# A change to a kernel

A Trainium2 kernel in raw Bass. Each change is traced through the code before it is run; then its result is given, and at the end why.

## The inputs

From the reference program:

~~~python
kernel_name = 'mk_prb_d1_jaxref_r8_7d6433'
~~~

The reference program's inputs, by name, type and shape:

~~~text
L0_attn_x: float32 [8, 512, 128]
L0_attn_W_Q: float32 [128, 128]
L0_attn_W_K: float32 [128, 128]
L0_attn_W_V: float32 [128, 128]
L0_attn_W_O: float32 [128, 128]
L0_ffn_Wg: float32 [8, 128]
L0_ffn_W1: float32 [8, 352, 128]
L0_ffn_W2: float32 [8, 128, 352]
L0_ffn_W3: float32 [8, 352, 128]
~~~

## The kernel

This version passes the check below. Parts that the changes do not touch are left out, as marked.

~~~python
from contextlib import ExitStack
import concourse.bass as bass
from concourse import mybir
F32 = mybir.dt.float32
BF16 = mybir.dt.bfloat16
I32 = mybir.dt.int32
ALU = mybir.AluOpType
ACT = mybir.ActivationFunctionType
AX = mybir.AxisListType
P = 128
B, L, D = 8, 512, 128
H, HD = 16, 8
NT = L // P
TILES = B * NT
E, HID, TOPK = 8, 352, 2
EPS = 1e-5
G = 4
GROUPS = H // G
STEPS = GROUPS * NT
PAIRS = H // 2
TERMS = 6
ROWS = 2 * TERMS * HD
MROWS = 2 * 3
Q_TERMS = [0, 1, 2, 0, 1, 0]
K_TERMS = [0, 0, 0, 1, 1, 2]
CH = [(0, 128), (128, 128), (256, 96)]
XT = (TOPK * TILES * P + E * (P - 1)) // P
XT += -XT % 4
ROW = D + 1
USES = [
    (1, "A", "maxT", 1), (2, "A", "ctxT", -1), (3, "A", "ctxnT", -1), (4, "A", "out", -1),
# ... lines 32 to 35 left out
PER_BATCH = len(USES)
ROUTE = B - 3
USES.append((15, "A", "count", 0))
SENDS = 24
EXPERTS_AT = 8
def active(b, use):
    _, _, kind, rel = use
    if kind in ("maxT", "ctxT"):
        return 0 <= GROUPS * b + rel < GROUPS * B
    if kind == "count":
        return b == ROUTE
    return 0 <= b + rel < B
IDENTITY = 3
CONSTANTS = IDENTITY + 16
ORDER = {}
# ... lines 51 to 54 left out
def at(base, slope, d):
    return base + slope * d if not isinstance(d, int) else base + slope * d
def block_kernel(nc, x, w_q, w_k, w_v, w_o, w_g, w1, w2, w3, cos_t, sin_t, own_head, out):
    with ExitStack() as ctx:
        def sb(name, shape, dt=F32):
            return ctx.enter_context(nc.sbuf_tensor(name, shape, dt))
        def sem(name):
            return ctx.enter_context(nc.semaphore(name))
        ps = ctx.enter_context(nc.psum_tensor("ps", [P, 8, 512], F32))
# ... lines 64 to 75 left out
        ident = sb("ident", [P, P])
        ident_bf = sb("ident_bf", [P, P], BF16)
        w1_sb = sb("w1_sb", [P, E, HID])
        w3_sb = sb("w3_sb", [P, E, HID])
        w2_sb = sb("w2_sb", [P, E, 3, D])
        stats = sb("stats", [P, TILES, 6])
        mv = sb("mv", [P, TILES, 2])
        var, root, rstd = sb("var", [P, TILES]), sb("root", [P, TILES]), sb("rstd", [P, TILES])
        xn = sb("xn", [P, NT, D])
# ... lines 85 to 121 left out
        dest = sb("dest", [P, TILES], I32)
        before = sb("before", [P, P], BF16)
        ones_bf = sb("ones_bf", [P, P], BF16)
        blank = sb("blank", [P, 8, ROW])
        xt = [sb(f"xt{i}", [P, ROW]) for i in range(4)]
        xT = [xn[:, i, :] for i in range(2)]
        gate = [rest[:].rearrange("p k l -> p (k l)")[:, HID * i:HID * (i + 1)] for i in range(2)]
        flat = parts[:].rearrange("p k t l -> p (k t l)").bitcast(F32)
        hid = [flat[:, HID * i:HID * (i + 1)] for i in range(2)]
        hidT = [flat[:, 2 * HID + 3 * P * i:2 * HID + 3 * P * (i + 1)].rearrange("p (c n) -> p c n", c=3)
                for i in range(2)]
        y_sb = [v_stage[:, i, :] for i in range(4)]
        y_to = [sb(f"y_to{i}", [P, 1], I32) for i in range(4)]
        y_in = [a[:].rearrange("p k (t d) -> p k t d", t=NT) for a in (rope_a, rope_b)]
        slots = nc.dram_tensor("slots", (XT * P, ROW), F32).ap()
        results = nc.dram_tensor("results", (2 * TILES * P + 8 * P, D), F32).ap()
        q_dram = nc.dram_tensor("q_terms", (2, 2, TERMS, HD * H, L), BF16).ap()
        x_first, x_rest, w_loaded, ffn_w_loaded = sem("x_first"), sem("x_rest"), sem("w_loaded"), sem("ffn_w_loaded")
        consts = sem("consts")
# ... lines 141 to 152 left out
        slots_blank = sem("slots_blank")
        r_shift, r_exp, r_chosen, routed = sem("r_shift"), sem("r_exp"), sem("r_chosen"), sem("routed")
        first_sent, second_sent, dest_moved = sem("first_sent"), sem("second_sent"), sem("dest_moved")
        xt_loaded = [sem(f"xt_loaded{i}") for i in range(4)]
        y_sent = [sem(f"y_sent{i}") for i in range(4)]
        xT_made, xT_copied, up_done = sem("xT_made"), sem("xT_copied"), sem("up_done")
        gate_made, hid_made = sem("gate_made"), sem("hid_made")
        hT_made, hidT_copied, y_made, y_copied = sem("hT_made"), sem("hidT_copied"), sem("y_made"), sem("y_copied")
        y_loaded = [sem(f"y_loaded{i}") for i in range(2)]
# ... lines 162 to 165 left out
        out_dram = out.rearrange("b (t p) d -> b p t d", p=P)
        def wait(eng, semaphore, value):
            if not isinstance(value, int):
                value = eng.to_reg(value)
                eng.wait_ge(x_first, 16)
            eng.wait_ge(semaphore, value)
        def use_no(b, kind, rel, d):
            return at(ORDER[(b, kind, rel)], PER_BATCH, d)
        def uses(b, s, slot):
            return [u for u in USES if u[0] == s and u[1] == slot and active(b, u)]
        def pipeline(eng, step, experts):
            for b in (-2, -1):
                for s in range(STEPS):
                    step(b, s, 0)
            for s in range(5):
                step(0, s, 0)
            with eng.Fori(0, (ROUTE - 1) // 2) as it:
                for u in (0, 1):
                    for s in range(5, STEPS):
                        step(u, s, it * 2)
                    for s in range(5):
                        step(u + 1, s, it * 2)
            for b in range(ROUTE - 1, B):
                for s in range(5 if b == ROUTE - 1 else 0, STEPS):
                    step(b, s, 0)
                    if (b, s) == (B - 1, EXPERTS_AT):
                        experts()
            for s in range(5):
                step(B, s, 0)
        def expert_loop(eng, tile, drain):
            for j in range(4):
                tile(j, 0)
            with eng.Fori(1, XT // 4) as it:
                for j in range(4):
                    tile(j, it * 4)
            drain()
        @block.sync
        def _(sp):
            sp.dma_start(x_sb[:, 0:NT, :], x_dram[0]).then_inc(x_first, 16)
# ... lines 205 to 211 left out
            def step(b, s, d):
                par = (b + 1) % 2
                if s == 0 and 0 <= b + 1 < B:
                    wait(sp, parts_made, at(b + 2, 1, d))
                    if b + 1 >= 1:
                        wait(sp, stacks_loaded, at(4 * 16 * (b + 1), 64, d))
                    for qk, terms in enumerate((Q_TERMS, K_TERMS)):
                        for t, part in enumerate(terms):
                            sp.dma_start(q_dram[par, qk, t], parts[:, qk, part, :]).then_inc(terms_written, 16)
                if s == 2 and 0 <= b + 1 < B:
                    wait(sp, terms_written, at(2 * TERMS * 16 * (b + 2), 2 * TERMS * 16, d))
                    if b == -1:
                        sp.wait_ge(zeros_made, 2)
                    if b + 1 >= 2:
                        wait(sp, scores_made, at(4 * STEPS * b, 4 * STEPS, d))
                    for qk in (0, 1):
                        for hh in (0, 1):
                            r0 = hh * TERMS * HD
                            src = q_dram[par, qk].rearrange("t (d p two) l -> two (t d) p l", two=2, d=HD)[hh]
                            dst = q_st[par][r0:r0 + TERMS * HD, :, :] if qk == 0 else \
                                k_st[par][r0:r0 + TERMS * HD, hh:H:2, :]
                            sp.dma_start(dst, src).then_inc(stacks_loaded, 16)
                for u in USES:
                    if u[0] == s and u[2] == "maxT" and active(b, u):
                        grp, n = GROUPS * b + u[3], use_no(b, "maxT", u[3], d)
                        wait(sp, misc_emptied, n + 1)
                        pb = (b + u[3] // GROUPS) % 2
                        for pr in range(G // 2):
                            sp.dma_start(q_st[pb][ROWS:ROWS + MROWS, 2 * (u[3] % GROUPS) + pr, :],
                                         mrow[MROWS * pr:MROWS * (pr + 1), :]).then_inc(max_rows, 16)
                if (b, s) == (B - 1, EXPERTS_AT + 1):
                    for r in range(4):
                        wait(sp, y_sent[r], 16 * XT // 4)
                    load_results(0)
                    load_results(1)
                if (b, s) == (0, 3):
                    late_loads()
                c = STEPS * (b - B + 1) + s - EXPERTS_AT - 2
                if 0 <= c < B:
                    wait(sp, combined, c + 1)
                    if c + 2 < B:
                        load_results(c + 2)
                    if c < B - 1:
                        sp.dma_start(out_dram[c], x_sb[:, NT * c:NT * (c + 1), :]).then_inc(stored, 16)
            def late_loads():
                sp.wait_ge(consts, CONSTANTS)
                for j in range(0, XT, 8):
                    sp.dma_start(slots[j * P:(j + 8) * P].rearrange("(t p) n -> p t n", p=P), blank[:]
                                 ).then_inc(slots_blank, 16)
                sp.dma_start(w1_sb[:], w1).then_inc(ffn_w_loaded, 16)
                sp.dma_start(w3_sb[:], w3).then_inc(ffn_w_loaded, 16)
                for c, (h0, n) in enumerate(CH):
                    sp.dma_start(w2_sb[0:n, :, c, :], w2[h0:h0 + n]).then_inc(ffn_w_loaded, 16)
            def load_results(c):
                for k in (0, 1):
                    src = results[(k * TILES + NT * c) * P:(k * TILES + NT * (c + 1)) * P]
                    sp.dma_start(y_in[c % 2][:, k], src.rearrange("(t p) d -> p t d", p=P)
                                 ).then_inc(y_loaded[c % 2], 16)
            def experts():
                wait(sp, second_sent, 16 * TILES)
                def tile(j, d):
                    if not (isinstance(d, int) and j < 4):
                        wait(sp, xT_copied, d + (j - 3))
                    r = j % 4
                    sp.dma_start(xt[r][:], slots[bass.ds((d + j) * P, P), :]).then_inc(xt_loaded[r], 16)
                expert_loop(sp, tile, lambda: None)
            pipeline(sp, step, experts)
            wait(sp, misc_emptied, len(ORDER))
            c = B - 1
            sp.dma_start(out_dram[c], x_sb[:, NT * c:NT * (c + 1), :]).then_inc(stored, 16)
            sp.wait_ge(stored, 16 * B)
        @block.tensor
        def _(pe):
            pe.wait_ge(w_loaded, 7 * 16)
            pe.wait_ge(consts, IDENTITY)
            pe.wait_ge(rot_made, 1)
            def shared(b, u, d):
                kind, rel = u[2], u[3]
                n = use_no(b, kind, rel, d)
                if ORDER[(b, kind, rel)] > 0:
                    pe.wait_ge(misc_emptied, n)
                if kind == "maxT":
                    pe.wait_ge(max_split, at(GROUPS * b + rel + 1, GROUPS, d))
                    dst = ps_misc.bitcast(BF16)
                    for qb in range(NT):
                        last = nc.tensor.transpose(dst[0:3 * G, qb * P:(qb + 1) * P],
                                                   msplit[:, qb].rearrange("p g t -> p (g t)"), ident_bf[:])
                elif kind == "ctxT":
                    pe.wait_ge(ctx_copied, at(GROUPS * b + rel + 1, GROUPS, d))
                    for qb in range(NT):
                        last = nc.tensor.transpose(ps_misc[:, qb * P:(qb + 1) * P],
                                                   ctx_sb[:, qb * P:(qb + 1) * P], ident[:])
                elif kind == "ctxnT":
                    for qb in range(NT):
                        last = nc.tensor.transpose(ps_misc[:, qb * P:(qb + 1) * P], ctxn[:, qb, :], ident[:])
                elif kind == "out":
                    for qb in range(NT):
                        last = nc.tensor.matmul(ps_misc[:, qb * P:(qb + 1) * P], ctxnT[:, qb * P:(qb + 1) * P],
                                                woT[:], start=True, stop=True)
                elif kind == "xnT":
                    pe.wait_ge(xn_made, at(b + rel + 1, 1, d))
                    for t in range(NT):
                        last = nc.tensor.transpose(ps_misc[:, t * P:(t + 1) * P], xn[:, t, :], ident[:])
                elif kind == "count":
                    pe.wait_ge(r_chosen, 1)
                    m = r_mask[:].rearrange("p e t -> p (e t)")
                    nc.tensor.matmul(ps_misc[:, 0:E * TILES], before[:], m, start=True, stop=True)
                    last = nc.tensor.matmul(ps_misc[:, E * TILES:2 * E * TILES], ones_bf[:], m, start=True, stop=True)
                elif kind in ("v0", "v1"):
                    t0 = 2 * int(kind[1])
                    for t in (0, 1):
                        last = nc.tensor.matmul(ps_misc[:, t * (D + E):(t + 1) * (D + E)],
                                                xnT[:, (t0 + t) * P:(t0 + t + 1) * P], wvg[:], start=True, stop=True)
                else:
                    w = {"q": wqT, "qrot": wqr, "k": wkT, "krot": wkr}[kind]
                    last = nc.tensor.matmul(ps_misc[:], w[:], xnT[:], start=True, stop=True)
                last.then_inc(misc_filled, 1)
# ... lines 329 to 382 left out
                for u in uses(b, s, "B"):
                    shared(b, u, d)
            def experts():
                pe.wait_ge(ffn_w_loaded, 5 * 16)
                pe.wait_ge(routed, 1)
                pe.wait_ge(misc_emptied, ORDER[(B - 1, "ctxT", 0)] + 1)
                pe.wait_ge(probs_made, 4 * (STEPS * (B - 1) + EXPERTS_AT + 1))
                pe.wait_ge(max_found, 2 * STEPS * B)
                pe.wait_ge(ctx_copied, GROUPS * (B - 1) + 2)
                def expert_of(j, d):
                    ap = ex_i[0:1, j:j + 1] if isinstance(d, int) else ex_i[0:1, bass.ds(d + j, 1)]
                    return pe.value_load(ap, min_val=0, max_val=E - 1)
                def turn(j, d):
                    pe.wait_ge(xt_loaded[j % 4], 16 * (j // 4 + 1) if isinstance(d, int) else d * 4 + 16 * (j // 4 + 1))
                    if not (isinstance(d, int) and j < 1):
                        pe.wait_ge(xT_copied, d + j)
                    nc.tensor.transpose(ps[:, 7, 0:P], xt[j % 4][:, 0:D], ident[:]).then_inc(xT_made, 1)
                def up(j, d):
                    e = expert_of(j, d)
                    pe.wait_ge(xT_copied, d + (j + 1))
                    if not (isinstance(d, int) and j < 2):
                        pe.wait_ge(hid_made, d + (j - 1))
                    for k, w in enumerate((w1_sb, w3_sb)):
                        last = nc.tensor.matmul(ps[:, 2 * (j % 2) + k, 0:HID], xT[j % 2],
                                                w[:, bass.ds(e, 1), :].rearrange("p a n -> p (a n)"),
                                                start=True, stop=True)
                    last.then_inc(up_done, 1)
                def turn_hidden(j, d):
                    pe.wait_ge(hid_made, d + (j + 1))
                    if not (isinstance(d, int) and j < 2):
                        pe.wait_ge(hidT_copied, 2 * d + 2 * (j - 1))
                    for i, (h0, m) in enumerate(CH):
                        last = nc.tensor.transpose(ps[0:m, 4 + j % 2, i * P:(i + 1) * P], hid[j % 2][:, h0:h0 + m],
                                                   ident[:])
                    last.then_inc(hT_made, 1)
                def down(j, d):
                    e = expert_of(j, d)
                    pe.wait_ge(hidT_copied, 2 * d + 2 * (j + 1))
                    if not (isinstance(d, int) and j < 1):
                        pe.wait_ge(y_copied, d + j)
                    for i, (h0, m) in enumerate(CH):
                        last = nc.tensor.matmul(ps[:, 6, 0:D], hidT[j % 2][0:m, i, :],
                                                w2_sb[0:m, bass.ds(e, 1), i, :].rearrange("p a n -> p (a n)"),
                                                start=(i == 0), stop=(i == 2))
                    last.then_inc(y_made, 1)
                def tile(j, d):
                    up(j, d)
                    if not (isinstance(d, int) and j + d == XT - 1):
                        turn(j + 1, d)
                    if not (isinstance(d, int) and j < 2):
                        down(j - 2, d)
                    if not (isinstance(d, int) and j < 1):
                        turn_hidden(j - 1, d)
                turn(0, 0)
                for j in range(4):
                    tile(j, 0)
                with pe.Fori(1, XT // 4 - 1) as it:
                    for j in range(4):
                        tile(j, it * 4)
                for j in range(XT - 4, XT):
                    tile(j, 0)
                down(XT - 2, 0)
                turn_hidden(XT - 1, 0)
                down(XT - 1, 0)
                pe.wait_ge(y_copied, XT)
            pipeline(pe, step, experts)
        @block.scalar
        def _(act):
            def shared(b, u, d):
                kind, rel = u[2], u[3]
                if kind not in ("maxT", "ctxnT", "xnT", "v0", "v1"):
                    return
                n = use_no(b, kind, rel, d)
                act.wait_ge(misc_filled, n + 1)
                if kind == "maxT":
                    if GROUPS * b + rel >= 1:
                        act.wait_ge(max_rows, at(32 * (GROUPS * b + rel), 32 * GROUPS, d))
                    nc.scalar.copy(mrow[:], ps_misc.bitcast(BF16)[0:3 * G, 0:L]).then_inc(misc_emptied, 1)
                elif kind == "ctxnT":
                    nc.scalar.copy(ctxnT[:], ps_misc[:]).then_inc(misc_emptied, 1)
                elif kind == "xnT":
                    nc.scalar.copy(xnT[:], ps_misc[:]).then_inc(misc_emptied, 1)
                else:
                    t0 = 2 * int(kind[1])
                    if kind == "v0" and b + rel >= 1:
                        act.wait_ge(v_placed, at(b + rel, 1, d))
                    both = ps_misc[:, 0:2 * (D + E)].rearrange("p (t n) -> p t n", t=2)
                    nc.scalar.copy(v_stage[:, t0:t0 + 2, :], both[:, :, 0:D])
                    nc.scalar.copy(logits[:, :, bass.ds(at(NT * (b + rel) + t0, NT, d), 2)],
                                   both[:, :, D:D + E].rearrange("p t e -> p e t")).then_inc(misc_emptied, 1)
            def step(b, s, d):
                live = 0 <= b < B
                if b < 0 and s == 0:
                    t0, t1 = (0, NT) if b == -2 else (NT, TILES)
                    act.wait_ge(var_made, b + 3)
                    nc.scalar.activation(root[:, t0:t1], var[:, t0:t1], ACT.Sqrt).then_inc(root_made, 1)
                def exps(j0, j1):
                    for j in range(j0, j1):
                        n = 4 * (STEPS * b + s) + j
                        if j % 4 == 0 and n >= 8:
                            act.wait_ge(pv_done, at(n // 4 - 1, STEPS, d))
                        act.wait_ge(scores_made, at(n + 1, 4 * STEPS, d))
                        nc.scalar.activation(probs[:, n % 8, :], ps_s[:, j % 2, :], ACT.Exp,
                                             scale=float(HD) ** -0.5).then_inc(probs_made, 1)
                if live:
                    exps(0, 1)
                for u in USES:
                    if (u[0], u[1]) == (s - 1, "B") and active(b, u):
                        shared(b, u, d)
                n = STEPS * b + s - 1
                if n >= NT and n % NT == 0 and n // NT <= GROUPS * B and (b, s) != (B - 1, EXPERTS_AT + 1):
                    copy_context(n // NT - 1, b, d)
                if live:
                    exps(1, 4)
                for u in uses(b, s, "A"):
                    shared(b, u, d)
                if (b, s) == (B - 1, EXPERTS_AT):
                    copy_context(GROUPS * b + 1, b, d)
                if (b, s) == (ROUTE, 11):
                    act.wait_ge(r_shift, 1)
                    nc.scalar.activation(r_e[:], r_s[:], ACT.Exp).then_inc(r_exp, 1)
            def copy_context(grp, b, d):
                act.wait_ge(pv_done, at(NT * (grp + 1), STEPS, d))
                if grp >= 1:
                    act.wait_ge(misc_filled, ctx_use(grp - 1, b, d) + 1)
                nc.scalar.copy(ctx_sb[:], ps_ctx[:]).then_inc(ctx_copied, 1)
            def ctx_use(grp, b, d):
                for (bb, kind, rel), n in ORDER.items():
                    if kind == "ctxT" and GROUPS * bb + rel == grp:
                        return at(n, PER_BATCH, d)
            def experts():
                def back(j, d):
                    act.wait_ge(hT_made, d + (j + 1))
                    if not (isinstance(d, int) and j < 2):
                        act.wait_ge(y_made, d + (j - 1))
                    nc.scalar.copy(hidT[j % 2][:, 0:2, :],
                                   ps[:, 4 + j % 2, 0:2 * P].rearrange("p (c n) -> p c n", c=2))
                    nc.scalar.copy(hidT[j % 2][0:CH[2][1], 2, :],
                                   ps[0:CH[2][1], 4 + j % 2, 2 * P:3 * P]).then_inc(hidT_copied, 2)
                def tile(j, d):
                    act.wait_ge(up_done, d + (j + 1))
                    if not (isinstance(d, int) and j < 2):
                        act.wait_ge(hid_made, d + (j - 1))
                    nc.scalar.activation(gate[j % 2], ps[:, 2 * (j % 2), 0:HID], ACT.Silu).then_inc(gate_made, 1)
                    if not (isinstance(d, int) and j < 1):
                        back(j - 1, d)
                expert_loop(act, tile, lambda: back(XT - 1, 0))
            pipeline(act, step, experts)
        @block.vector
        def _(dve):
            count = [0]
            def link(ins, per=None):
                ins.then_inc(dve_seq, 1)
                return ins
# ... lines 537 to 549 left out
            PER = GROUPS
# ... lines 551 to 584 left out
            def shared(b, u, d):
                kind, rel = u[2], u[3]
                if kind in ("maxT", "ctxnT", "xnT", "v0", "v1"):
                    return
                n = use_no(b, kind, rel, d)
                dve.wait_ge(misc_filled, n + 1)
                if kind == "ctxT":
                    g = (GROUPS + rel) % GROUPS
                    t4 = ps_misc.rearrange("p (q j c) -> p q j c", q=NT, j=G)
                    link(nc.vector.reciprocal(ctx_r[:], t4[:, :, :, HD]))
                    dve.wait_ge(dve_seq, at(seq_at[("ctx", b, rel)] + 1, PER, d))
                    nc.vector.tensor_tensor(
                        ctxn[:, :, g * G * HD:(g + 1) * G * HD].rearrange("p q (j c) -> p q j c", j=G),
                        t4[:, :, :, 0:HD], ctx_r[:].rearrange("p q (j one) -> p q j one", one=1).to_broadcast(
                            [P, NT, G, HD]), ALU.mult).then_inc(misc_emptied, 1)
                elif kind == "out":
                    sl = x_sb[:, bass.ds(at(NT * (b + rel), NT, d), NT), :]
                    if b + rel == B - 1:
                        dve.wait_ge(combined, B)
                    nc.vector.tensor_tensor(sl, ps_misc.rearrange("p (t n) -> p t n", t=NT), sl,
                                            ALU.add).then_inc(misc_emptied, 1)
                elif kind == "count":
                    place()
                else:
                    if kind == "q" and b + rel >= 1:
                        dve.wait_ge(parts_made, at(b + rel, 1, d))
                    dst = (rope_a if kind in "qk" else rope_b)[:, 0 if kind[0] == "q" else 1, :]
                    nc.vector.tensor_tensor(dst, ps_misc[:], (cos_sb if kind in "qk" else sin_sb)[:],
                                            ALU.mult).then_inc(misc_emptied, 1)
            def step(b, s, d):
                g, kb = s // NT, s % NT
                grp = GROUPS * b + g + 2
                def reduce(half):
                    m = 2 * (NT * grp + kb) + half
                    dve.wait_ge(max_scores, at(m + 1, 2 * STEPS, d))
                    nc.vector.tensor_reduce(negm[:, g % 2, 2 * half:2 * half + 2, kb],
                                            ps_m[:, 2 * half:2 * half + 2, :], axis=AX.X, op=ALU.max,
                                            negate=True).then_inc(max_found, 1)
                if 0 <= grp < GROUPS * B:
                    if kb == 0 and grp >= 2:
                        dve.wait_ge(max_split, at(grp - 1, GROUPS, d))
                    reduce(0)
                if s == 5 and 0 <= b + 2 < B:
                    layer_norm(b, d)
                for u in uses(b, s, "A"):
                    shared(b, u, d)
                if 0 <= grp < GROUPS * B:
                    reduce(1)
                if s == 0 and b == -1:
                    dve.wait_ge(x_rest, 16 * (B - 1))
                    statistics(1, NT, TILES)
                if (b, s) == (ROUTE, 10):
                    shift_logits()
                if (b, s) == (ROUTE, 12):
                    scores()
                if b == ROUTE and s in (13, 14):
                    choose(s - 13)
                for u in uses(b, s, "B"):
                    shared(b, u, d)
                if (b, s) == (ROUTE + 1, 0):
                    place_rows()
                c = STEPS * (b - B + 1) + s - EXPERTS_AT - 2
                if 0 <= c < B:
                    combine(c)
            chain = [0]
            def then(ins):
                chain[0] += 1
                ins.then_inc(r_seq, 1)
                dve.wait_ge(r_seq, chain[0])
            def by_tile(a):
                return a.rearrange("p e t -> p t e")
            def over_e(a, n=E):
                return a.rearrange("p (one t) -> p one t", one=1).to_broadcast([P, n, TILES])
# ... lines 658 to 725 left out
            def experts():
                def copy_xT(j, d):
                    dve.wait_ge(xT_made, d + (j + 1))
                    if not (isinstance(d, int) and j < 4):
                        dve.wait_ge(y_sent[j % 4], d * 4 + 16 * (j // 4))
                    nc.vector.tensor_copy(y_to[j % 4][:], xt[j % 4][:, D:D + 1].bitcast(I32))
                    if not (isinstance(d, int) and j < 2):
                        dve.wait_ge(up_done, d + (j - 1))
                    nc.vector.tensor_copy(xT[j % 2], ps[:, 7, 0:P]).then_inc(xT_copied, 1)
                def copy_y(j, d):
                    dve.wait_ge(y_made, d + (j + 1))
                    if not (isinstance(d, int) and j < 4):
                        dve.wait_ge(y_sent[j % 4], d * 4 + 16 * (j // 4))
                    nc.vector.tensor_copy(y_sb[j % 4], ps[:, 6, 0:D]).then_inc(y_copied, 1)
                def tile(j, d):
                    if not (isinstance(d, int) and j + d == XT - 1):
                        copy_xT(j + 1, d)
                    dve.wait_ge(gate_made, d + (j + 1))
                    if not (isinstance(d, int) and j < 2):
                        dve.wait_ge(hT_made, d + (j - 1))
                    nc.vector.tensor_tensor(hid[j % 2], gate[j % 2], ps[:, 2 * (j % 2) + 1, 0:HID],
                                            ALU.mult).then_inc(hid_made, 1)
                    if not (isinstance(d, int) and j < 2):
                        copy_y(j - 2, d)
                copy_xT(0, 0)
                for j in range(4):
                    tile(j, 0)
                with dve.Fori(1, XT // 4 - 1) as it:
                    for j in range(4):
                        tile(j, it * 4)
                for j in range(XT - 4, XT):
                    tile(j, 0)
                copy_y(XT - 2, 0)
                copy_y(XT - 1, 0)
            nc.vector.memset(r_zero[:], 0.0)
# ... lines 761 to 764 left out
        def _(pool):
            made = [0]
            def then(ins):
                made[0] += 1
                ins.then_inc(consts, 1)
                pool.wait_ge(consts, made[0])
            then(nc.gpsimd.memset(ident[:], 0.0))
# ... lines 772 to 776 left out
            def more_constants():
# ... lines 778 to 787 left out
                then(nc.gpsimd.iota(dest[:], pattern=[[P, TILES]], base=0, channel_multiplier=1))
                then(nc.gpsimd.tensor_copy(rows[:, :, D].bitcast(I32), dest[:]))
                then(nc.gpsimd.memset(blank[:], 0.0))
                then(nc.gpsimd.iota(blank[:, :, D].bitcast(I32), pattern=[[P, 8]], base=2 * TILES * P,
                                    channel_multiplier=1))
                assert made[0] == CONSTANTS
            M_LINKS, S_LINKS = 3, 5
# ... lines 795 to 803 left out
            PER = GROUPS * M_LINKS + 2 * S_LINKS - 1
# ... lines 805 to 857 left out
            def send(i):
                per = -(-2 * TILES // SENDS)
                for n in range(i * per, min((i + 1) * per, 2 * TILES)):
                    k, t = n // TILES, n % TILES
                    if n == 0:
                        pool.wait_ge(routed, 1)
                        pool.wait_ge(slots_blank, 16 * (XT // 8))
                        pool.wait_ge(rows_kept, B)
                    if n == TILES:
                        pool.wait_ge(first_sent, 16 * TILES)
                        nc.gpsimd.iota(rows[:, :, D].bitcast(I32), pattern=[[P, TILES]], base=TILES * P,
                                       channel_multiplier=1).then_inc(dest_moved, 1)
                        pool.wait_ge(dest_moved, 1)
                    nc.gpsimd.indirect_dma_start(
                        out=slots, out_offset=bass.IndirectOffsetOnAxis(ap=slot[:, k, t:t + 1], axis=0),
                        in_=rows[:, t, :], in_offset=None).then_inc((first_sent, second_sent)[k], 16)
            def experts():
                def tile(j, d):
                    wait(pool, y_copied, d + (j + 1))
                    nc.gpsimd.indirect_dma_start(
                        out=results, out_offset=bass.IndirectOffsetOnAxis(ap=y_to[j % 4][:], axis=0),
                        in_=y_sb[j % 4], in_offset=None).then_inc(y_sent[j % 4], 16)
                expert_loop(pool, tile, lambda: None)
            pipeline(pool, step, experts)
INS = ["x", "w_q", "w_k", "w_v", "w_o", "w_g", "w1", "w2", "w3", "cos_t", "sin_t", "own_head"]
def kernel(L0_attn_x, L0_attn_W_Q, L0_attn_W_K, L0_attn_W_V, L0_attn_W_O, L0_ffn_Wg, L0_ffn_W1, L0_ffn_W2, L0_ffn_W3):
    import numpy as np
    import concourse.bacc as bacc
    from concourse.bass_utils import run_bass_kernel_spmd
    inv = np.float32(1.0) / np.float32(10000.0) ** (np.arange(0, HD, 2, dtype=np.float32) / np.float32(HD))
    angle = np.outer(inv, np.arange(L, dtype=np.float32)).astype(np.float32)
    cos_t = np.repeat(np.cos(angle), 2 * H, axis=0).astype(np.float32)
    sin_t = np.repeat(np.sin(angle), 2 * H, axis=0).astype(np.float32)
    own_head = np.zeros((2, 3, H // 2, 2, L // 2), np.uint32)
    own_head[0, :, :, 0] = own_head[1, :, :, 1] = 0x3F803F80
    own_head = own_head.view(np.float32).reshape(MROWS, H, L // 2)
    def lay(a, *axes):
        return np.ascontiguousarray(np.transpose(np.asarray(a), axes))
    def by_dimension(w):
        return lay(np.asarray(w).reshape(H, HD, D), 2, 1, 0).reshape(D, D)
    arrays = dict(x=np.ascontiguousarray(L0_attn_x), w_q=by_dimension(L0_attn_W_Q), w_k=by_dimension(L0_attn_W_K),
                  w_v=lay(L0_attn_W_V, 1, 0), w_o=lay(L0_attn_W_O, 1, 0), w_g=lay(L0_ffn_Wg, 1, 0),
                  w1=lay(L0_ffn_W1, 2, 0, 1), w2=lay(L0_ffn_W2, 2, 0, 1), w3=lay(L0_ffn_W3, 2, 0, 1),
                  cos_t=cos_t, sin_t=sin_t, own_head=own_head)
    nc = bacc.Bacc("TRN2", target_bir_lowering=False, num_devices=1)
    args = [nc.dram_tensor(f"in_{n}", arrays[n].shape, F32, kind="ExternalInput").ap() for n in INS]
    out = nc.dram_tensor("out", (B, L, D), F32, kind="ExternalOutput").ap()
    block_kernel(nc, *args, out)
    r = run_bass_kernel_spmd(nc, [{f"in_{n}": arrays[n] for n in INS}], core_ids=[0])
    return r.results[0]["out"]
~~~

## The check

Each version is built for the chip and then run in the instruction-level simulator with its race detector on. The run must end, and the outputs must be finite and agree with the reference within bounds. A version can fail by a data race, a semaphore race, a deadlock, NaN or inf, wrong values, a read of memory that it has not written, or a refusal by the build. The simulator fills memory that was never written with NaN and refuses most reads of bytes that still belong to an earlier tile.

## Change 1, to the kernel above

~~~diff
--- before.py
+++ after.py
@@ -23,9 +23,12 @@
 MROWS = 2 * 3
 Q_TERMS = [0, 1, 2, 0, 1, 0]
 K_TERMS = [0, 0, 0, 1, 1, 2]
-CH = [(0, 128), (128, 128), (256, 96)]
+CHUNKS = -(-HID // P)
+LAST = HID - (CHUNKS - 1) * P
 XT = (TOPK * TILES * P + E * (P - 1)) // P
-XT += -XT % 4
+UNROLL = 8
+XT += -XT % UNROLL
+BLANKS = 6
 ROW = D + 1
 USES = [
     (1, "A", "maxT", 1), (2, "A", "ctxT", -1), (3, "A", "ctxnT", -1), (4, "A", "out", -1),
@@ -77,7 +80,7 @@
         ident_bf = sb("ident_bf", [P, P], BF16)
         w1_sb = sb("w1_sb", [P, E, HID])
         w3_sb = sb("w3_sb", [P, E, HID])
-        w2_sb = sb("w2_sb", [P, E, 3, D])
+        w2_sb = sb("w2_sb", [P, E, CHUNKS, D])
         stats = sb("stats", [P, TILES, 6])
         mv = sb("mv", [P, TILES, 2])
         var, root, rstd = sb("var", [P, TILES]), sb("root", [P, TILES]), sb("rstd", [P, TILES])
@@ -122,19 +125,19 @@
         dest = sb("dest", [P, TILES], I32)
         before = sb("before", [P, P], BF16)
         ones_bf = sb("ones_bf", [P, P], BF16)
-        blank = sb("blank", [P, 8, ROW])
+        blank = sb("blank", [P, BLANKS, ROW])
         xt = [sb(f"xt{i}", [P, ROW]) for i in range(4)]
-        xT = [xn[:, i, :] for i in range(2)]
+        xT = [xn[:, i, :] for i in range(4)]
         gate = [rest[:].rearrange("p k l -> p (k l)")[:, HID * i:HID * (i + 1)] for i in range(2)]
         flat = parts[:].rearrange("p k t l -> p (k t l)").bitcast(F32)
         hid = [flat[:, HID * i:HID * (i + 1)] for i in range(2)]
-        hidT = [flat[:, 2 * HID + 3 * P * i:2 * HID + 3 * P * (i + 1)].rearrange("p (c n) -> p c n", c=3)
+        hidT = [flat[:, 2 * HID + CHUNKS * P * i:2 * HID + CHUNKS * P * (i + 1)].rearrange("p (c n) -> p c n", n=P)
                 for i in range(2)]
         y_sb = [v_stage[:, i, :] for i in range(4)]
-        y_to = [sb(f"y_to{i}", [P, 1], I32) for i in range(4)]
+        y_to = [sb(f"y_to{i}", [P, 1], I32) for i in range(UNROLL)]
         y_in = [a[:].rearrange("p k (t d) -> p k t d", t=NT) for a in (rope_a, rope_b)]
         slots = nc.dram_tensor("slots", (XT * P, ROW), F32).ap()
-        results = nc.dram_tensor("results", (2 * TILES * P + 8 * P, D), F32).ap()
+        results = nc.dram_tensor("results", ((2 * TILES + BLANKS) * P, D), F32).ap()
         q_dram = nc.dram_tensor("q_terms", (2, 2, TERMS, HD * H, L), BF16).ap()
         x_first, x_rest, w_loaded, ffn_w_loaded = sem("x_first"), sem("x_rest"), sem("w_loaded"), sem("ffn_w_loaded")
         consts = sem("consts")
@@ -155,7 +158,8 @@
         first_sent, second_sent, dest_moved = sem("first_sent"), sem("second_sent"), sem("dest_moved")
         xt_loaded = [sem(f"xt_loaded{i}") for i in range(4)]
         y_sent = [sem(f"y_sent{i}") for i in range(4)]
-        xT_made, xT_copied, up_done = sem("xT_made"), sem("xT_copied"), sem("up_done")
+        xT_made, xT_copied = sem("xT_made"), sem("xT_copied")
+        gate_done, up_done = sem("gate_done"), sem("up_done")
         gate_made, hid_made = sem("gate_made"), sem("hid_made")
         hT_made, hidT_copied, y_made, y_copied = sem("hT_made"), sem("hidT_copied"), sem("y_made"), sem("y_copied")
         y_loaded = [sem(f"y_loaded{i}") for i in range(2)]
@@ -192,13 +196,16 @@
                         experts()
             for s in range(5):
                 step(B, s, 0)
-        def expert_loop(eng, tile, drain):
-            for j in range(4):
+        def expert_loop(eng, tile):
+            for j in range(UNROLL):
                 tile(j, 0)
-            with eng.Fori(1, XT // 4) as it:
-                for j in range(4):
-                    tile(j, it * 4)
-            drain()
+            with eng.Fori(1, XT // UNROLL - 1) as it:
+                for j in range(UNROLL):
+                    tile(j, it * UNROLL)
+            for j in range(XT - UNROLL, XT):
+                tile(j, 0)
+        def peeled(j, d, n):
+            return isinstance(d, int) and j < n
         @block.sync
         def _(sp):
             sp.dma_start(x_sb[:, 0:NT, :], x_dram[0]).then_inc(x_first, 16)
@@ -231,6 +238,14 @@
                             dst = q_st[par][r0:r0 + TERMS * HD, :, :] if qk == 0 else \
                                 k_st[par][r0:r0 + TERMS * HD, hh:H:2, :]
                             sp.dma_start(dst, src).then_inc(stacks_loaded, 16)
+                if s == 7 and 0 <= b < B:
+                    load_expert(b, d)
+                if s == 6 and b >= 0 and XT // 4 * b < XT:
+                    wait(sp, consts, CONSTANTS)
+                    for i in range(0, XT // 4, BLANKS):
+                        first = at((XT // 4 * b + i) * P, XT // 4 * P, d)
+                        sp.dma_start(slots[bass.ds(first, BLANKS * P)].rearrange("(t p) n -> p t n", p=P),
+                                     blank[:]).then_inc(slots_blank, 16)
                 for u in USES:
                     if u[0] == s and u[2] == "maxT" and active(b, u):
                         grp, n = GROUPS * b + u[3], use_no(b, "maxT", u[3], d)
@@ -244,8 +259,6 @@
                         wait(sp, y_sent[r], 16 * XT // 4)
                     load_results(0)
                     load_results(1)
-                if (b, s) == (0, 3):
-                    late_loads()
                 c = STEPS * (b - B + 1) + s - EXPERTS_AT - 2
                 if 0 <= c < B:
                     wait(sp, combined, c + 1)
@@ -253,15 +266,13 @@
                         load_results(c + 2)
                     if c < B - 1:
                         sp.dma_start(out_dram[c], x_sb[:, NT * c:NT * (c + 1), :]).then_inc(stored, 16)
-            def late_loads():
-                sp.wait_ge(consts, CONSTANTS)
-                for j in range(0, XT, 8):
-                    sp.dma_start(slots[j * P:(j + 8) * P].rearrange("(t p) n -> p t n", p=P), blank[:]
-                                 ).then_inc(slots_blank, 16)
-                sp.dma_start(w1_sb[:], w1).then_inc(ffn_w_loaded, 16)
-                sp.dma_start(w3_sb[:], w3).then_inc(ffn_w_loaded, 16)
-                for c, (h0, n) in enumerate(CH):
-                    sp.dma_start(w2_sb[0:n, :, c, :], w2[h0:h0 + n]).then_inc(ffn_w_loaded, 16)
+            def load_expert(e, d):
+                ex = bass.ds(at(e, 1, d), 1)
+                sp.dma_start(w1_sb[:, ex, :], w1[:, ex, :]).then_inc(ffn_w_loaded, 16)
+                sp.dma_start(w3_sb[:, ex, :], w3[:, ex, :]).then_inc(ffn_w_loaded, 16)
+                for c in range(CHUNKS):
+                    n = P if c < CHUNKS - 1 else LAST
+                    sp.dma_start(w2_sb[0:n, ex, c, :], w2[c * P:c * P + n, ex, :]).then_inc(ffn_w_loaded, 16)
             def load_results(c):
                 for k in (0, 1):
                     src = results[(k * TILES + NT * c) * P:(k * TILES + NT * (c + 1)) * P]
@@ -270,11 +281,11 @@
             def experts():
                 wait(sp, second_sent, 16 * TILES)
                 def tile(j, d):
-                    if not (isinstance(d, int) and j < 4):
+                    if not peeled(j, d, 4):
                         wait(sp, xT_copied, d + (j - 3))
-                    r = j % 4
-                    sp.dma_start(xt[r][:], slots[bass.ds((d + j) * P, P), :]).then_inc(xt_loaded[r], 16)
-                expert_loop(sp, tile, lambda: None)
+                    sp.dma_start(xt[j % 4][:], slots[bass.ds((d + j) * P, P), :]).then_inc(
+                        xt_loaded[j % 4], 16)
+                expert_loop(sp, tile)
             pipeline(sp, step, experts)
             wait(sp, misc_emptied, len(ORDER))
             c = B - 1
@@ -383,7 +394,7 @@
                 for u in uses(b, s, "B"):
                     shared(b, u, d)
             def experts():
-                pe.wait_ge(ffn_w_loaded, 5 * 16)
+                pe.wait_ge(ffn_w_loaded, (2 + CHUNKS) * E * 16)
                 pe.wait_ge(routed, 1)
                 pe.wait_ge(misc_emptied, ORDER[(B - 1, "ctxT", 0)] + 1)
                 pe.wait_ge(probs_made, 4 * (STEPS * (B - 1) + EXPERTS_AT + 1))
@@ -393,54 +404,50 @@
                     ap = ex_i[0:1, j:j + 1] if isinstance(d, int) else ex_i[0:1, bass.ds(d + j, 1)]
                     return pe.value_load(ap, min_val=0, max_val=E - 1)
                 def turn(j, d):
-                    pe.wait_ge(xt_loaded[j % 4], 16 * (j // 4 + 1) if isinstance(d, int) else d * 4 + 16 * (j // 4 + 1))
-                    if not (isinstance(d, int) and j < 1):
-                        pe.wait_ge(xT_copied, d + j)
-                    nc.tensor.transpose(ps[:, 7, 0:P], xt[j % 4][:, 0:D], ident[:]).then_inc(xT_made, 1)
-                def up(j, d):
-                    e = expert_of(j, d)
-                    pe.wait_ge(xT_copied, d + (j + 1))
-                    if not (isinstance(d, int) and j < 2):
-                        pe.wait_ge(hid_made, d + (j - 1))
-                    for k, w in enumerate((w1_sb, w3_sb)):
-                        last = nc.tensor.matmul(ps[:, 2 * (j % 2) + k, 0:HID], xT[j % 2],
-                                                w[:, bass.ds(e, 1), :].rearrange("p a n -> p (a n)"),
-                                                start=True, stop=True)
-                    last.then_inc(up_done, 1)
+                    pe.wait_ge(xt_loaded[j % 4], at(16 * (j // 4 + 1), 4, d))
+                    if not peeled(j, d, 2):
+                        pe.wait_ge(xT_copied, d + (j - 1))
+                    nc.tensor.transpose(ps[:, 5 + 2 * (j % 2), 0:P], xt[j % 4][:, 0:D], ident[:]).then_inc(xT_made, 1)
+                def up(j, e, k):
+                    nc.tensor.matmul(ps[:, 2 * (j % 2) + k, 0:HID], xT[j % 4],
+                                     (w1_sb, w3_sb)[k][:, bass.ds(e, 1), :].rearrange("p a n -> p (a n)"),
+                                     start=True, stop=True).then_inc((gate_done, up_done)[k], 1)
                 def turn_hidden(j, d):
                     pe.wait_ge(hid_made, d + (j + 1))
-                    if not (isinstance(d, int) and j < 2):
-                        pe.wait_ge(hidT_copied, 2 * d + 2 * (j - 1))
-                    for i, (h0, m) in enumerate(CH):
-                        last = nc.tensor.transpose(ps[0:m, 4 + j % 2, i * P:(i + 1) * P], hid[j % 2][:, h0:h0 + m],
+                    if not peeled(j, d, 1):
+                        pe.wait_ge(hidT_copied, d + j)
+                    for c in range(CHUNKS):
+                        m = P if c < CHUNKS - 1 else LAST
+                        last = nc.tensor.transpose(ps[0:m, 4, c * P:(c + 1) * P], hid[j % 2][:, c * P:c * P + m],
                                                    ident[:])
                     last.then_inc(hT_made, 1)
                 def down(j, d):
                     e = expert_of(j, d)
-                    pe.wait_ge(hidT_copied, 2 * d + 2 * (j + 1))
-                    if not (isinstance(d, int) and j < 1):
+                    pe.wait_ge(hidT_copied, d + (j + 1))
+                    if not peeled(j, d, 1):
                         pe.wait_ge(y_copied, d + j)
-                    for i, (h0, m) in enumerate(CH):
-                        last = nc.tensor.matmul(ps[:, 6, 0:D], hidT[j % 2][0:m, i, :],
-                                                w2_sb[0:m, bass.ds(e, 1), i, :].rearrange("p a n -> p (a n)"),
-                                                start=(i == 0), stop=(i == 2))
+                    for c in range(CHUNKS):
+                        m = P if c < CHUNKS - 1 else LAST
+                        last = nc.tensor.matmul(ps[:, 6, 0:D], hidT[j % 2][0:m, c, :],
+                                                w2_sb[0:m, bass.ds(e, 1), c, :].rearrange("p a n -> p (a n)"),
+                                                start=(c == 0), stop=(c == CHUNKS - 1))
                     last.then_inc(y_made, 1)
                 def tile(j, d):
-                    up(j, d)
-                    if not (isinstance(d, int) and j + d == XT - 1):
-                        turn(j + 1, d)
-                    if not (isinstance(d, int) and j < 2):
+                    e = expert_of(j, d)
+                    pe.wait_ge(xT_copied, d + (j + 1))
+                    if not peeled(j, d, 2):
+                        pe.wait_ge(hid_made, d + (j - 1))
+                    up(j, e, 0)
+                    up(j, e, 1)
+                    if not peeled(j, d, 2):
                         down(j - 2, d)
-                    if not (isinstance(d, int) and j < 1):
+                    if not (isinstance(d, int) and j >= XT - 2):
+                        turn(j + 2, d)
+                    if not peeled(j, d, 1):
                         turn_hidden(j - 1, d)
                 turn(0, 0)
-                for j in range(4):
-                    tile(j, 0)
-                with pe.Fori(1, XT // 4 - 1) as it:
-                    for j in range(4):
-                        tile(j, it * 4)
-                for j in range(XT - 4, XT):
-                    tile(j, 0)
+                turn(1, 0)
+                expert_loop(pe, tile)
                 down(XT - 2, 0)
                 turn_hidden(XT - 1, 0)
                 down(XT - 1, 0)
@@ -511,22 +518,23 @@
                     if kind == "ctxT" and GROUPS * bb + rel == grp:
                         return at(n, PER_BATCH, d)
             def experts():
+                def tile(j, d):
+                    act.wait_ge(gate_done, d + (j + 1))
+                    if not peeled(j, d, 2):
+                        act.wait_ge(hid_made, d + (j - 1))
+                    nc.scalar.activation(gate[j % 2], ps[:, 2 * (j % 2), 0:HID], ACT.Silu).then_inc(gate_made, 1)
+                    if not peeled(j, d, 1):
+                        back(j - 1, d)
                 def back(j, d):
                     act.wait_ge(hT_made, d + (j + 1))
-                    if not (isinstance(d, int) and j < 2):
+                    if not peeled(j, d, 2):
                         act.wait_ge(y_made, d + (j - 1))
-                    nc.scalar.copy(hidT[j % 2][:, 0:2, :],
-                                   ps[:, 4 + j % 2, 0:2 * P].rearrange("p (c n) -> p c n", c=2))
-                    nc.scalar.copy(hidT[j % 2][0:CH[2][1], 2, :],
-                                   ps[0:CH[2][1], 4 + j % 2, 2 * P:3 * P]).then_inc(hidT_copied, 2)
-                def tile(j, d):
-                    act.wait_ge(up_done, d + (j + 1))
-                    if not (isinstance(d, int) and j < 2):
-                        act.wait_ge(hid_made, d + (j - 1))
-                    nc.scalar.activation(gate[j % 2], ps[:, 2 * (j % 2), 0:HID], ACT.Silu).then_inc(gate_made, 1)
-                    if not (isinstance(d, int) and j < 1):
-                        back(j - 1, d)
-                expert_loop(act, tile, lambda: back(XT - 1, 0))
+                    nc.scalar.copy(hidT[j % 2][:, 0:CHUNKS - 1, :],
+                                   ps[:, 4, 0:(CHUNKS - 1) * P].rearrange("p (c n) -> p c n", n=P))
+                    nc.scalar.copy(hidT[j % 2][0:LAST, CHUNKS - 1, :],
+                                   ps[0:LAST, 4, (CHUNKS - 1) * P:CHUNKS * P]).then_inc(hidT_copied, 1)
+                expert_loop(act, tile)
+                back(XT - 1, 0)
             pipeline(act, step, experts)
         @block.vector
         def _(dve):
@@ -726,35 +734,31 @@
             def experts():
                 def copy_xT(j, d):
                     dve.wait_ge(xT_made, d + (j + 1))
-                    if not (isinstance(d, int) and j < 4):
-                        dve.wait_ge(y_sent[j % 4], d * 4 + 16 * (j // 4))
-                    nc.vector.tensor_copy(y_to[j % 4][:], xt[j % 4][:, D:D + 1].bitcast(I32))
-                    if not (isinstance(d, int) and j < 2):
-                        dve.wait_ge(up_done, d + (j - 1))
-                    nc.vector.tensor_copy(xT[j % 2], ps[:, 7, 0:P]).then_inc(xT_copied, 1)
+                    if not peeled(j, d, UNROLL):
+                        dve.wait_ge(y_sent[j % 4], at(16 * (j // 4 - 1), 4, d))
+                    nc.vector.tensor_copy(y_to[j % UNROLL][:], xt[j % 4][:, D:D + 1].bitcast(I32))
+                    if not peeled(j, d, 4):
+                        dve.wait_ge(up_done, d + (j - 3))
+                    nc.vector.tensor_copy(xT[j % 4], ps[:, 5 + 2 * (j % 2), 0:P]).then_inc(xT_copied, 1)
                 def copy_y(j, d):
                     dve.wait_ge(y_made, d + (j + 1))
-                    if not (isinstance(d, int) and j < 4):
-                        dve.wait_ge(y_sent[j % 4], d * 4 + 16 * (j // 4))
+                    if not peeled(j, d, 4):
+                        dve.wait_ge(y_sent[j % 4], at(16 * (j // 4), 4, d))
                     nc.vector.tensor_copy(y_sb[j % 4], ps[:, 6, 0:D]).then_inc(y_copied, 1)
                 def tile(j, d):
-                    if not (isinstance(d, int) and j + d == XT - 1):
-                        copy_xT(j + 1, d)
+                    if not (isinstance(d, int) and j >= XT - 2):
+                        copy_xT(j + 2, d)
                     dve.wait_ge(gate_made, d + (j + 1))
-                    if not (isinstance(d, int) and j < 2):
+                    dve.wait_ge(up_done, d + (j + 1))
+                    if not peeled(j, d, 2):
                         dve.wait_ge(hT_made, d + (j - 1))
                     nc.vector.tensor_tensor(hid[j % 2], gate[j % 2], ps[:, 2 * (j % 2) + 1, 0:HID],
                                             ALU.mult).then_inc(hid_made, 1)
-                    if not (isinstance(d, int) and j < 2):
+                    if not peeled(j, d, 2):
                         copy_y(j - 2, d)
                 copy_xT(0, 0)
-                for j in range(4):
-                    tile(j, 0)
-                with dve.Fori(1, XT // 4 - 1) as it:
-                    for j in range(4):
-                        tile(j, it * 4)
-                for j in range(XT - 4, XT):
-                    tile(j, 0)
+                copy_xT(1, 0)
+                expert_loop(dve, tile)
                 copy_y(XT - 2, 0)
                 copy_y(XT - 1, 0)
             nc.vector.memset(r_zero[:], 0.0)
@@ -788,7 +792,7 @@
                 then(nc.gpsimd.iota(dest[:], pattern=[[P, TILES]], base=0, channel_multiplier=1))
                 then(nc.gpsimd.tensor_copy(rows[:, :, D].bitcast(I32), dest[:]))
                 then(nc.gpsimd.memset(blank[:], 0.0))
-                then(nc.gpsimd.iota(blank[:, :, D].bitcast(I32), pattern=[[P, 8]], base=2 * TILES * P,
+                then(nc.gpsimd.iota(blank[:, :, D].bitcast(I32), pattern=[[P, BLANKS]], base=2 * TILES * P,
                                     channel_multiplier=1))
                 assert made[0] == CONSTANTS
             M_LINKS, S_LINKS = 3, 5
@@ -861,7 +865,7 @@
                     k, t = n // TILES, n % TILES
                     if n == 0:
                         pool.wait_ge(routed, 1)
-                        pool.wait_ge(slots_blank, 16 * (XT // 8))
+                        pool.wait_ge(slots_blank, 16 * (XT // BLANKS))
                         pool.wait_ge(rows_kept, B)
                     if n == TILES:
                         pool.wait_ge(first_sent, 16 * TILES)
@@ -875,9 +879,9 @@
                 def tile(j, d):
                     wait(pool, y_copied, d + (j + 1))
                     nc.gpsimd.indirect_dma_start(
-                        out=results, out_offset=bass.IndirectOffsetOnAxis(ap=y_to[j % 4][:], axis=0),
+                        out=results, out_offset=bass.IndirectOffsetOnAxis(ap=y_to[j % UNROLL][:], axis=0),
                         in_=y_sb[j % 4], in_offset=None).then_inc(y_sent[j % 4], 16)
-                expert_loop(pool, tile, lambda: None)
+                expert_loop(pool, tile)
             pipeline(pool, step, experts)
 INS = ["x", "w_q", "w_k", "w_v", "w_o", "w_g", "w1", "w2", "w3", "cos_t", "sin_t", "own_head"]
 def kernel(L0_attn_x, L0_attn_W_Q, L0_attn_W_K, L0_attn_W_V, L0_attn_W_O, L0_ffn_Wg, L0_ffn_W1, L0_ffn_W2, L0_ffn_W3):
~~~

### Trace

**Step 1. The hunks in order.**
- Constants: `CH` becomes `CHUNKS`, `LAST`. `UNROLL = 8` and `BLANKS = 6` are new.
- `w2_sb`, `hidT`: the same shapes written with `CHUNKS`. `blank` shrinks from 8 to 6 tiles, `xT` grows to four views of `xn`, `y_to` to eight, `results` shrinks.
- Semaphore `gate_done` is new.
- `expert_loop` is unrolled by 8 with a peeled tail; `peeled` is new.
- SP: weights load per expert at s == 7 and slot blanks at s == 6, both with run-time offsets; `late_loads` goes.
- PE: `turn` runs two ahead on banks 5 and 7, `turn_hidden` uses bank 4 only, gate and up matmuls signal separately, and `ffn_w_loaded` has a new count.
- ACT: waits on `gate_done`; `hidT_copied` counts by 1.
- DVE: `copy_xT` runs two ahead, with new waits.
- Pool: `iota` over 6, a new `slots_blank` count, `y_to[j % UNROLL]`.

**Step 2. Constants.** TILES is 32, so XT is (8192 + 1016) // 128 = 71, and `-71 % 8` is 1, giving 72 as before. CHUNKS is 3 and LAST is 96, equal to the old `CH`. `hidT` occupies the same words. SBUF falls by 2·129·4 = 1032 bytes for `blank` and gains four small tiles. No printed line still uses `CH`; the left-out ranges cannot be searched.

**Step 3. Are the blanks all written, and in bounds?** ROUTE is 5, so the Fori has it = 0, 1 with d = 0, 2 and traces u = 0, 1; s = 6 lies within its range(5, STEPS). The actual batches are 0 to 3. Later batches have 18·b >= 72 and skip. Each batch issues i = 0, 6, 12, so 12 DMAs, matching `16 * (XT // BLANKS)` = 192. The last start is (18+12)·128 + 2304·2 = 8448, and 8448 + 768 = 9216 = 72·128, the exact end. Both operands are [128, 6, 129]. `wait(sp, consts, CONSTANTS)` precedes the read of `blank`. Moving that wait from (0,3) to (0,6) adds no cycle, since Pool formerly reached the count without SP passing (0,3).

**Step 4. Can blank result rows be written by two tiles at once?** Rows run from 8192 to 8959 and `results` has 70·128 = 8960, so they are in bounds. Within a slot tile each row has its own p, so no index repeats. Tiles j and j+6 share rows. The scatter of j+6 waits for `copy_y(j+6)`; DVE issued `copy_y(j+4)` earlier, which waited for `y_sent[j % 4]` at 16·(j//4+1), the completed scatter of tile j. The reuse distance of 6 exceeds the 4 that this needs.

**Step 5. Expert weights.** `load_expert` covers b = 0..3 in the Fori and 4..7 in the tail, once each: 8·5·16 = 640, equal to `(2 + CHUNKS) * E * 16`. On SP, (7,7) comes before experts at (7,8). `w1[:, ex, :]` is [128, 1, 352] on both sides; `w2[c*P:c*P+n, ex, :]` is [n, 1, 128] against `w2_sb[0:n, ex, c, :]`, with n = 96 for the last chunk and rows ending at 352. The run-time offset is on the free axis in SBUF. Whether the builder dislikes such an offset on both sides of a DMA is not stated by the Trainium skill; the printed lines show nothing against it.

**Step 6. Loop coverage.** The first loop runs tiles 0..7, Fori(1, 8) runs 8..63, the tail 64..71. SP, PE, ACT, DVE and Pool all use it. In the tail d is int 0 and j is at least 64, so nothing is peeled, and `j >= XT - 2` drops exactly the look-ahead of tiles 70 and 71. In the first loop that test is false.

**Step 7. xt, xT and banks 5/7.** Tile j's load waits for `xT_copied >= j-3`, so `copy_xT(j-4)` is finished, and that copy followed the transpose through `xT_made`. `turn(j)` writes bank 5 or 7, last read by `copy_xT(j-2)`; it waits for `xT_copied >= j-1`. `copy_xT(j)` overwrites xT[j % 4], read by up(j-4); it waits for `up_done >= j-3`. Each bound is exact. `xn[:, 2:4]` were read by the earlier xnT transposes; the Trainium skill's TensorE page has matmuls finish in program order, and DVE waits on the later `xT_made`.

Bank 5's first write is now `turn(1, 0)`, earlier than before. It still comes after the waits on `misc_emptied`, `probs_made`, `max_found` and `ctx_copied`, which also released bank 7. Which bank is which is left out, but these waits name every printed PSUM reader.

**Step 8. Gate and up.** After the gate matmul PE writes bank 2(j%2)+1 while ACT reads bank 2(j%2): the PSUM page puts collisions per bank and quadrant, so these differ. DVE waits for both `gate_made` and `up_done` at j+1. The next writers of the pair, up(j+2), wait for `hid_made >= j+1`. ACT's `gate` overwrite waits for the same reader.

**Step 9. Bank 4, now single.** turn_hidden(j) waits for `hidT_copied >= j`, so back(j-1) has read it. The increment sits on ACT's second copy, and ACT's queue is strict FIFO. down(j) waits for j+1. back(j) overwrites hidT[j%2] after `y_made >= j-1`, that is, down(j-2). All users of the old factor 2 are rewritten.

**Step 10. y_to and y_sent.** copy_xT(j) overwrites tile j-8's indices. Tile 8 waits for 16·(2-1) = 16, the first scatter on semaphore 0. In the Fori at d = 8, j+2 = 2 gives -16 + 32 = 16, which is tile 10 waiting for tile 2. Could two scatters fill the count together? Tile j-4's scatter needs copy_y(j-4), which waits for tile j-8's; only one is in flight per semaphore. For copy_y at d = 8 with index -2: remainder 2, -16 + 32 = 16, tile 6 waiting for tile 2. The final check of 16·18 = 288 holds.

**Step 11. Does the deeper look-ahead close a cycle?** At DVE tile j, copy_xT(j+2) needs turn(j+2), which PE issues after down(j-2). That needs back(j-2), in ACT tile j-1, and copy_y(j-3), in DVE tile j-1: both earlier. ACT tile j-1 needs gate_done j and turn_hidden(j-2), from PE tile j-1. PE tile j needs hid(j-2) and copy_xT(j), both from DVE tile j-2. copy_xT(j+2) needs scatter j-6, whose copy_y is in DVE tile j-4. At the start, turn(0) and turn(1) feed the two leading copies. At the end, down(70) needs back(70) in ACT tile 71, turn_hidden(71) needs hid(71), and down(71) needs back(71) and copy_y(70). Every dependency points backwards.

**Step 12. Weighing.** No fault was found in the printed lines. The riskiest new access is `y_to[j % UNROLL]`, rewritten two tiles ahead; it is closed by `at(16 * (j // 4 - 1), 4, d)`. The remaining doubt is the builder's handling of the dynamic DMAs in the Fori. The forecast is a pass.

Verdict before the run: it passes the check (chance of passing: 84 in 100).

### Result

The version passed the check.

## Why change 1 passed

A near version failed with a data race:

~~~text
RaceCondition: Single-core race (core 0)
WRITE(y_to0) without proper synchronization with prior op READ(y_to0) that updates y_sent0 to 16, but this WRITE only waited on y_sent0 >= 0.
Prior Instruction I-9130 :  PL DMACopy out=[dt.float32@results_set:[[128, 8320], [1, 128]]] in=[dt.float32@v_stage_set:[[512, 128], [1, 128]], dt.int32@y_to0_set:[[1, 128], [1, 1]], R[Pool_last_index_9128]] queue=qPoolDynamic mode=Copy oob_is_err=True cce_op=AluOpType.bypass single_packet=False ant_dge_precooked=False  update:S[y_sent0]+=16
Current Instruction I-7912 : DVE TensorCopy wait:S[xT_made]>=9 out=[dt.int32@y_to0_set:[[1, 128], [1, 1]]] in=[dt.int32@xt0_set+128:[[129, 128], [1, 1]]] 
~~~

From that version to this one (the hunks that bear on the fault; 6 others are left out):

~~~diff
--- before.py
+++ after.py
@@ -733,4 +735,6 @@
                 def copy_xT(j, d):
                     dve.wait_ge(xT_made, d + (j + 1))
+                    if not peeled(j, d, UNROLL):
+                        dve.wait_ge(y_sent[j % 4], at(16 * (j // 4 - 1), 4, d))
                     nc.vector.tensor_copy(y_to[j % UNROLL][:], xt[j % 4][:, D:D + 1].bitcast(I32))
                     if not peeled(j, d, 4):
~~~

The weak spot is the index buffer `y_to`. The change lets `copy_xT` run two tiles ahead, and `y_to[j % UNROLL]` is rewritten every eight tiles while a scatter DMA may still be reading it. The near version has the same eight buffers but no wait. Its message has DVE writing `y_to0` under `xT_made` >= 9, which is `copy_xT` for tile 8, while the Pool scatter that raises `y_sent0` to 16, tile 0's, reads it. DVE had waited for `y_sent0` only at 0.

Eight slots alone do not order the pair. DVE's first wait on that scatter would be in `copy_y` for tile 4, at the end of DVE tile 6; `copy_xT(8)` opens that same tile.

The passing code adds `dve.wait_ge(y_sent[j % 4], at(16 * (j // 4 - 1), 4, d))`. For tile 8 it asks for 16; for tile 10, as j = 2 with d = 8, -16 + 32 = 16. It closes no cycle: tile 0's scatter needs `copy_y(0)`, issued in DVE tile 2.

The deciding rule, from the message, is that a write must be synchronized with the earlier read of the same buffer, here by waiting for the semaphore count of that read. The DMA page likewise makes the full 16 the completion signal.

On a chip. No chip run of this version is shown, and a pass in the simulator leaves that open.

The trace in hindsight. The forecast was right. Step 10 decided it: it names the reuse of `y_to` eight tiles later and computes the wait of 16 for tiles 8 and 10; step 12 ranks that access riskiest. The near run confirms the choice.

Step 7 has a false statement: "Bank 5's first write is now `turn(1, 0)`". With `5 + 2 * (j % 2)`, `turn(0, 0)` writes bank 5 and `turn(1, 0)` bank 7. The waits it cites precede both turns, so its conclusion stands.

Step 7's bank map rested on left-out lines. The doubt in steps 5 and 12, run-time offsets on both sides of a DMA, is settled for this build and simulator only.

To carry over. When a copy into a buffer read by an indirect DMA is moved further ahead, check that the copy itself waits for the completion count of that slot's previous DMA. A later wait on the same engine, such as the one in `copy_y`, does not cover it, and more slots do so only if an earlier wait on that engine already covers the slot's previous DMA.
